# Cross-attention phase: how the gate logits and the attention-value products share PSUM bank 7, and the ordering of PE and DVE around the gate's top-k

A Trainium2 kernel in raw Bass, reviewed for correctness before it was run.

## The reference

~~~python
import numpy as np
import jax
import jax.numpy as jnp
def _softmax(x, axis=-1):
    return jax.nn.softmax(x, axis=axis)
def _gelu(x):
    return jax.nn.gelu(x, approximate=True)
def _silu(x):
    return jax.nn.silu(x)
def _sigmoid(x):
    return jax.nn.sigmoid(x)
def _layernorm(x, axis=-1, eps=1e-05):
    m = jnp.mean(x, axis=axis, keepdims=True)
    v = jnp.var(x, axis=axis, keepdims=True)
    return (x - m) / jnp.sqrt(v + eps)
def _scatter_add(tgt, idx, src, axis=0):
    return tgt.at[idx].add(src)
def _segment_sum(src, seg, n):
    return jax.ops.segment_sum(src, seg, n)
kernel_name = 'mk_decoder_postln_d1_seqx_r8_2612d7'
def setup_inputs(seed: int=0):
    np.random.seed(seed)
    _w = jnp.asarray
    def _rec_inputs():
        import jax
        import jax.numpy as jnp
        _rk = jax.random.key(seed)
        x = -0.0002928 + 1 * jax.random.normal(jax.random.fold_in(_rk, 1), (128, 64, 128), jnp.float32)
        _lenS = 64 - jax.random.randint(jax.random.fold_in(_rk, 7), (128,), 0, max(1, 64 // 4) + 1, jnp.int32)
        _lenS2 = 64 - jax.random.randint(jax.random.fold_in(_rk, 8), (128,), 0, max(1, 64 // 4) + 1, jnp.int32)
        _ctx_1024P = jax.random.normal(jax.random.fold_in(_rk, 11), (128, 16, 128), jnp.float32)
        _ctx_1024c = jax.random.dirichlet(jax.random.fold_in(_rk, 511), 0.3 * jnp.ones((16,), jnp.float32), (128, 64))
        _ctx_1024t = jnp.einsum('bsk,bkd->bsd', _ctx_1024c, _ctx_1024P)
        _ctx_1024t = _ctx_1024t * jax.lax.rsqrt(jnp.mean(jnp.square(_ctx_1024t)) + 1e-12) * 0.953939
        ctx_1024 = -1.39393e-06 + 0.999914 * (_ctx_1024t + 0.3 * jax.random.normal(jax.random.fold_in(_rk, 611), (128, 64, 128), jnp.float32))
        _validS = jnp.arange(64)[None, :] < _lenS[:, None]
        _validS2 = jnp.arange(64)[None, :] < _lenS2[:, None]
        _causal = jnp.tril(jnp.ones((64, 64), dtype=bool))
        mask_BxS2_ik0 = jnp.where(jnp.broadcast_to(_validS2[:, :], (128, 64)), 0, 1).astype(jnp.int32)
        return (x, ctx_1024, mask_BxS2_ik0)
    x, ctx_1024, mask_BxS2_ik0 = _rec_inputs()
    def _L0_attn_setup():
        import jax, jax.numpy as jnp
        import numpy as np
        D_MODEL, N_HEADS, D_FF = (128, 16, 512)
        SCALE = 0.1
        NUM_BITS = 8
        LEVELS = 1 << NUM_BITS
        HALF = LEVELS // 2
        MAX_EXP = 4
        EPS = 1e-05
        def pow2_weight(key, shape, max_exp=MAX_EXP):
            k1, k2 = jax.random.split(key)
            sign = jax.random.randint(k1, shape, -1, 2).astype(jnp.float32)
            e = jax.random.randint(k2, shape, max_exp, max_exp + 4).astype(jnp.float32)
            return sign * jnp.exp2(-e)
        def _layernorm(x, g, b):
            mu = jnp.mean(x, axis=-1, keepdims=True)
            var = jnp.var(x, axis=-1, keepdims=True)
            return (x - mu) * jax.lax.rsqrt(var + EPS) * g + b
        def _lookup_act(x):
            grid = (jnp.arange(LEVELS, dtype=jnp.float32) - HALF) * SCALE
            table = jax.nn.gelu(grid)
            idx = jnp.clip(jnp.round(x / SCALE).astype(jnp.int32) + HALF, 0, LEVELS - 1)
            return table[idx]
        def _linear_attention(x, wq, wk, wv, wo):
            B, S, D = x.shape
            H, Dh = (N_HEADS, D // N_HEADS)
            q = (x @ wq).reshape(B, S, H, Dh)
            k = (x @ wk).reshape(B, S, H, Dh)
            v = (x @ wv).reshape(B, S, H, Dh)
            phi_q = jax.nn.elu(q) + 1.0
            phi_k = jax.nn.elu(k) + 1.0
            kv = jnp.einsum('bshd,bshe->bhde', phi_k, v)
            z = jnp.sum(phi_k, axis=1)
            num = jnp.einsum('bshd,bhde->bshe', phi_q, kv)
            den = jnp.einsum('bshd,bhd->bsh', phi_q, z)[..., None] + 1e-06
            out = (num / den).reshape(B, S, D)
            return out @ wo
        key = jax.random.key(seed)
        ks = jax.random.split(key, 8)
        x = jax.random.normal(ks[0], (4, 256, D_MODEL), dtype=jnp.float32)
        return {'x': x, 'ln1_g': jnp.ones((D_MODEL,), jnp.float32), 'ln1_b': jnp.zeros((D_MODEL,), jnp.float32), 'wq': pow2_weight(ks[1], (D_MODEL, D_MODEL)), 'wk': pow2_weight(ks[2], (D_MODEL, D_MODEL)), 'wv': pow2_weight(ks[3], (D_MODEL, D_MODEL)), 'wo': pow2_weight(ks[4], (D_MODEL, D_MODEL)), 'ln2_g': jnp.ones((D_MODEL,), jnp.float32), 'ln2_b': jnp.zeros((D_MODEL,), jnp.float32), 'w1': pow2_weight(ks[5], (D_MODEL, D_FF)), 'w2': pow2_weight(ks[6], (D_FF, D_MODEL))}
    _L0_attn_all = _L0_attn_setup()
    _L0_attn_in = {k: v for k, v in _L0_attn_all.items() if k in ('ln1_g', 'ln1_b', 'wq', 'wk', 'wv', 'wo', 'ln2_g', 'ln2_b', 'w1', 'w2')}
    del _L0_attn_all
    def _L0_xattn_setup():
        import jax, jax.numpy as jnp
        import numpy as np
        B, S, D, H = (2, 256, 128, 16)
        DK = D // H
        SQRT_DK = DK ** 0.5
        NEG = -1000000000.0
        key = jax.random.key(seed)
        ks = jax.random.split(key, 7)
        scale = 1.0 / np.sqrt(D)
        return {'x': jax.random.normal(ks[0], (B, S, D), jnp.float32), 'encoder_output': jax.random.normal(ks[1], (B, S, D), jnp.float32), 'mask': jax.random.randint(ks[2], (B, S), 0, 2, jnp.int32), 'WQ': jax.random.normal(ks[3], (D, D), jnp.float32) * scale, 'WK': jax.random.normal(ks[4], (D, D), jnp.float32) * scale, 'WV': jax.random.normal(ks[5], (D, D), jnp.float32) * scale, 'WO': jax.random.normal(ks[6], (D, D), jnp.float32) * scale}
    _L0_xattn_all = _L0_xattn_setup()
    _L0_xattn_in = {k: v for k, v in _L0_xattn_all.items() if k in ('WQ', 'WK', 'WV', 'WO')}
    del _L0_xattn_all
    def _L0_ffn_setup():
        import jax, jax.numpy as jnp
        import numpy as np
        E = 8
        K = 2
        D = 128
        B, N = (4, 512)
        DC = 64
        key = jax.random.key(seed)
        ks = jax.random.split(key, 6)
        x = jax.random.normal(ks[0], (B, N, D), jnp.float32)
        cond = jax.random.normal(ks[1], (B, N, DC), jnp.float32)
        mask = jnp.ones((B, N), jnp.float32)
        W_shared = jax.random.normal(ks[2], (D, D), jnp.float32) * 0.02
        W_expert = jax.random.normal(ks[3], (D, D), jnp.float32) * 0.02
        W_gate = jax.random.normal(ks[4], (D, E - 1), jnp.float32) * 0.02
        bias = jnp.zeros((D,), jnp.float32)
        return dict(x=x, cond=cond, mask=mask, W_shared=W_shared, W_expert=W_expert, W_gate=W_gate, bias=bias)
    _L0_ffn_all = _L0_ffn_setup()
    _L0_ffn_in = {k: v for k, v in _L0_ffn_all.items() if k in ('cond', 'mask', 'W_shared', 'W_expert', 'W_gate', 'bias')}
    del _L0_ffn_all
    return {'x': x, 'ctx_1024': ctx_1024, 'mask_BxS2_ik0': mask_BxS2_ik0, 'L0_attn_ln1_g': _L0_attn_in['ln1_g'], 'L0_attn_ln1_b': _L0_attn_in['ln1_b'], 'L0_attn_wq': _L0_attn_in['wq'], 'L0_attn_wk': _L0_attn_in['wk'], 'L0_attn_wv': _L0_attn_in['wv'], 'L0_attn_wo': _L0_attn_in['wo'], 'L0_attn_ln2_g': _L0_attn_in['ln2_g'], 'L0_attn_ln2_b': _L0_attn_in['ln2_b'], 'L0_attn_w1': _L0_attn_in['w1'], 'L0_attn_w2': _L0_attn_in['w2'], 'L0_xattn_WQ': _L0_xattn_in['WQ'], 'L0_xattn_WK': _L0_xattn_in['WK'], 'L0_xattn_WV': _L0_xattn_in['WV'], 'L0_xattn_WO': _L0_xattn_in['WO'], 'L0_ffn_cond': _L0_ffn_in['cond'], 'L0_ffn_mask': _L0_ffn_in['mask'], 'L0_ffn_W_shared': _L0_ffn_in['W_shared'], 'L0_ffn_W_expert': _L0_ffn_in['W_expert'], 'L0_ffn_W_gate': _L0_ffn_in['W_gate'], 'L0_ffn_bias': _L0_ffn_in['bias']}
def reference(x, ctx_1024, mask_BxS2_ik0, L0_attn_ln1_g, L0_attn_ln1_b, L0_attn_wq, L0_attn_wk, L0_attn_wv, L0_attn_wo, L0_attn_ln2_g, L0_attn_ln2_b, L0_attn_w1, L0_attn_w2, L0_xattn_WQ, L0_xattn_WK, L0_xattn_WV, L0_xattn_WO, L0_ffn_cond, L0_ffn_mask, L0_ffn_W_shared, L0_ffn_W_expert, L0_ffn_W_gate, L0_ffn_bias):
    import jax
    import jax.numpy as jnp
    def _L0_attn_ref(x, ln1_g, ln1_b, wq, wk, wv, wo, ln2_g, ln2_b, w1, w2):
        import jax, jax.numpy as jnp
        import numpy as np
        D_MODEL, N_HEADS, D_FF = (128, 16, 512)
        SCALE = 0.1
        NUM_BITS = 8
        LEVELS = 1 << NUM_BITS
        HALF = LEVELS // 2
        MAX_EXP = 4
        EPS = 1e-05
        def pow2_weight(key, shape, max_exp=MAX_EXP):
            k1, k2 = jax.random.split(key)
            sign = jax.random.randint(k1, shape, -1, 2).astype(jnp.float32)
            e = jax.random.randint(k2, shape, max_exp, max_exp + 4).astype(jnp.float32)
            return sign * jnp.exp2(-e)
        def _layernorm(x, g, b):
            mu = jnp.mean(x, axis=-1, keepdims=True)
            var = jnp.var(x, axis=-1, keepdims=True)
            return (x - mu) * jax.lax.rsqrt(var + EPS) * g + b
        def _lookup_act(x):
            grid = (jnp.arange(LEVELS, dtype=jnp.float32) - HALF) * SCALE
            table = jax.nn.gelu(grid)
            idx = jnp.clip(jnp.round(x / SCALE).astype(jnp.int32) + HALF, 0, LEVELS - 1)
            return table[idx]
        def _linear_attention(x, wq, wk, wv, wo):
            B, S, D = x.shape
            H, Dh = (N_HEADS, D // N_HEADS)
            q = (x @ wq).reshape(B, S, H, Dh)
            k = (x @ wk).reshape(B, S, H, Dh)
            v = (x @ wv).reshape(B, S, H, Dh)
            phi_q = jax.nn.elu(q) + 1.0
            phi_k = jax.nn.elu(k) + 1.0
            kv = jnp.einsum('bshd,bshe->bhde', phi_k, v)
            z = jnp.sum(phi_k, axis=1)
            num = jnp.einsum('bshd,bhde->bshe', phi_q, kv)
            den = jnp.einsum('bshd,bhd->bsh', phi_q, z)[..., None] + 1e-06
            out = (num / den).reshape(B, S, D)
            return out @ wo
        x = x + _linear_attention(_layernorm(x, ln1_g, ln1_b), wq, wk, wv, wo)
        h = _layernorm(x, ln2_g, ln2_b)
        x = x + _lookup_act(h @ w1) @ w2
        return x
    def _L0_xattn_ref(x, encoder_output, mask, WQ, WK, WV, WO):
        import jax, jax.numpy as jnp
        import numpy as np
        B, S, D, H = (2, 256, 128, 16)
        DK = D // H
        SQRT_DK = DK ** 0.5
        NEG = -1000000000.0
        b, s, d = x.shape
        q = (x @ WQ).reshape(b, s, H, DK).transpose(0, 2, 1, 3)
        k = (encoder_output @ WK).reshape(b, s, H, DK).transpose(0, 2, 1, 3)
        v = (encoder_output @ WV).reshape(b, s, H, DK).transpose(0, 2, 1, 3)
        scores = jnp.einsum('bhqd,bhkd->bhqk', q, k) / SQRT_DK
        future = jnp.triu(jnp.ones((s, s), jnp.int32), 1)
        m = mask[:, None, :, None] + future[None, None, :, :]
        scores = jnp.where(m != 0, NEG, scores)
        attn = jax.nn.softmax(scores, axis=-1)
        ctx = jnp.einsum('bhqk,bhkd->bqhd', attn, v).reshape(b, s, d)
        return ctx @ WO
    def _L0_ffn_ref(x, cond, mask, W_shared, W_expert, W_gate, bias):
        import jax, jax.numpy as jnp
        import numpy as np
        E = 8
        K = 2
        D = 128
        B, N = (4, 512)
        DC = 64
        b, n, d = x.shape
        T = b * n
        xf = x.reshape(T, d)
        scores = jax.nn.softmax(xf @ W_gate, axis=-1)
        expert_weights, _ = jax.lax.top_k(scores, K)
        expert_weights = expert_weights / expert_weights.sum(-1, keepdims=True)
        expert_indices = (jnp.arange(T * K) % E).reshape(T, K)
        te = expert_indices.reshape(-1)
        w = expert_weights.reshape(-1)
        capacity = K * T // E
        order = jnp.argsort(te, stable=True)
        sorted_e = te[order]
        hist = jnp.bincount(te, length=E)
        starts = jnp.concatenate([jnp.zeros((1,), hist.dtype), jnp.cumsum(hist)[:-1]])
        pos = jnp.arange(T * K) - starts[sorted_e]
        valid = pos < capacity
        dest = jnp.where(valid, sorted_e * capacity + pos, E * capacity)
        tok = order // K
        gathered = jnp.zeros((E * capacity + 1, d), x.dtype).at[dest].set(xf[tok])
        gathered = gathered[:-1]
        y = gathered @ W_expert.T
        contrib = w[order][:, None] * y[jnp.minimum(dest, E * capacity - 1)]
        moe_out = jnp.zeros((T, d), x.dtype).at[tok].add(jnp.where(valid[:, None], contrib, 0.0))
        shared = xf @ W_shared.T
        out = (shared + moe_out + bias).reshape(b, n, d)
        return out
    x = _layernorm(x + _L0_attn_ref(x, L0_attn_ln1_g, L0_attn_ln1_b, L0_attn_wq, L0_attn_wk, L0_attn_wv, L0_attn_wo, L0_attn_ln2_g, L0_attn_ln2_b, L0_attn_w1, L0_attn_w2), axis=-1)
    x = _layernorm(x + _L0_xattn_ref(x, ctx_1024, mask_BxS2_ik0, L0_xattn_WQ, L0_xattn_WK, L0_xattn_WV, L0_xattn_WO), axis=-1)
    x = _layernorm(x + _L0_ffn_ref(x, L0_ffn_cond, L0_ffn_mask, L0_ffn_W_shared, L0_ffn_W_expert, L0_ffn_W_gate, L0_ffn_bias), axis=-1)
    return x
_drawn_inputs = setup_inputs
def setup_inputs(seed=0):
    import zlib
    import numpy as np
    out = dict(_drawn_inputs(seed))
    spreads = {'L0_attn_ln1_g': (1.0, 0.6),
     'L0_attn_ln1_b': (0.0, 0.8),
     'L0_attn_ln2_g': (1.0, 0.6),
     'L0_attn_ln2_b': (0.0, 2.0),
     'L0_ffn_bias': (0.0, 0.1)}
    factors = {'L0_attn_wq': 8.0,
     'L0_attn_wk': 8.0,
     'L0_attn_wv': 6.595,
     'L0_attn_wo': 6.545,
     'L0_ffn_W_gate': 64.0}
    for name, (base, spread) in spreads.items():
        noise = np.random.default_rng([zlib.crc32(name.encode()), seed]).standard_normal(out[name].shape)
        drawn = base * np.exp(spread * noise) if base else spread * noise
        out[name] = jnp.asarray(drawn.astype(out[name].dtype))
    for name, factor in factors.items():
        out[name] = (out[name] * factor).astype(out[name].dtype)
    return out
~~~

## The kernel before

This version failed with a data race:

~~~text
PsumBankConflict: PSUM bank conflict (core 0): PE WRITE(pair3) and the earlier DVE WRITE(pair3) both use PSUM bank 7, partitions 0-31, and nothing orders them: the earlier instruction is DVE instruction #872 and engine PE is only synchronized with DVE instructions through #871. Two engines may not access one 2048-byte PSUM bank within the same 32-partition quadrant at the same time, reads included and whether or not their bytes overlap (here partitions 0-127 on DVE and 0-63 on PE): the bank is one single-ported RAM per partition and the hardware does not arbitrate. On trn2 the NEFF runs to completion and NRT reports TRAINIUM_NC_ERROR_TYPE_PSUM_COLLISION (NRT_EXEC_COMPLETED_WITH_ERR, code 1004), a colliding read can return corrupted data and a colliding Activation or DVE write is mostly dropped; measured for every pairing of a PE write, an Activation read or write and a DVE read or write in one block, clean across quadrants and across banks. Order the two with a semaphore wait, or put them on different banks. (neuron-cc's scheduler fences such pairs, in a pass concourse does not run; Tile serializes the accesses to each PSUM bank.)
Prior Instruction I-5250 : DVE Memset out=[dt.float32@pair3_set+656:[[1024, 128], [1, 32]]] mode=Const constant=4284592614  update:S[pad_ready]++1
[cut]
~~~

Parts that the change does not touch are left out, as marked.

~~~python
from contextlib import ExitStack
import numpy as np
import concourse.bass as bass
from concourse import mybir
F32 = mybir.dt.float32
BF16 = mybir.dt.bfloat16
I32 = mybir.dt.int32
ALU = mybir.AluOpType
ACT = mybir.ActivationFunctionType
AX = mybir.AxisListType
P = 128
B, S, D = 128, 64, 128
H = 16
DH = D // H
FF = 512
NF = FF // P
NT = B * S // P
TG = 4
NG = NT // TG
GW = TG * P
HV = DH + 1
HH = H // 2
FH = D // 2
HDMA = 5
ARENA = 2 * HH * GW
KDMA = 2 * HDMA * 16
NE = 7
TOPW = 8
EPS = 1e-5
DEN_EPS = 1e-6
LEVELS = 256
HALF = LEVELS // 2
QSTEP = 0.1
ROUND = 1.5 * 2.0 ** 23
NEG = -2.0 ** 32
LOWEST = -3.0e38
def decoder_layer(nc, x, ctx, mask, ln1_g, ln1_b, wq, wk, wv, wo, ln2_g, ln2_b, w1, w2,
                  xq, xk, xv, xo, w_shared_t, w_expert_t, w_gate, bias, out):
    es = ExitStack()
    def sb(name, shape, dt=F32):
        return es.enter_context(nc.sbuf_tensor(name, shape, dt))
    def pb(name, shape, dt=F32):
        return es.enter_context(nc.psum_tensor(name, shape, dt))
    def sem(name):
        return es.enter_context(nc.semaphore(name))
# ... lines 46 to 48 left out
    with es:
        X = sb("X", [P, NT, D])
        X1 = sb("X1", [P, NT, D])
        w_q = sb("w_q", [P, D])
        w_kv = sb("w_kv", [P, 2 * D])
# ... lines 54 to 63 left out
        ones_row = sb("ones_row", [1, P])
        mask_i = sb("mask_i", [P, NT], I32)
        row_scale = sb("row_scale", [P, NT])
        ident = sb("ident", [P, P])
        ident_bf = sb("ident_bf", [P, P], BF16)
# ... lines 69 to 125 left out
        with ExitStack() as early_memory:
            arena = early_memory.enter_context(nc.sbuf_tensor("arena", [P, ARENA], F32))
# ... lines 128 to 185 left out
        p_xposed, pT_ready, pv_done = sem("p_xposed"), sem("pT_ready"), sem("pv_done")
        xrec_ready, xatt_ready, xatt_xposed, xattT_ready = (sem(n) for n in
            ("xrec_ready", "xatt_ready", "xatt_xposed", "xattT_ready"))
        xproj_done, y1_ready, y2_xposed, y2T_ready = (sem(n) for n in
            ("xproj_done", "y1_ready", "y2_xposed", "y2T_ready"))
        pad_ready, logits_done, wsum_ready = sem("pad_ready"), sem("logits_done"), sem("wsum_ready")
        z_ready, z_xposed, zT_ready = sem("z_ready"), sem("z_xposed"), sem("zT_ready")
        moe_done, moe_ready = sem("moe_done"), sem("moe_ready")
        top_ready, topd_ready, tope_ready, gate_step = (sem(n) for n in
            ("top_ready", "topd_ready", "tope_ready", "gate_step"))
        block = es.enter_context(nc.Block())
        def after(eng, semaphore, count):
# ... lines 198 to 203 left out
        def next_phase(s):
            return s + 2 - NG if isinstance(s, int) and NG <= s + 2 < NG + 2 else None
        def pipeline(eng, step, first=-1, last=NG):
            for s in range(first, last + 1):
# ... lines 208 to 272 left out
        ALL_WEIGHTS = 16 * len(weights)
# ... lines 274 to 316 left out
        def _(pool):
# ... lines 318 to 382 left out
            def copy_y(g, p):
                pool.wait_ge(ln_a.done, g + 1)
                pool.wait_ge(h2_xposed, NG - 1 if isinstance(g, int) and g == 0 else NG)
                after(pool, y_xposed, g - 1)
                apart(pool)
# ... lines 388 to 439 left out
        def _(act):
# ... lines 441 to 527 left out
            def phase3(s, p, slots=range(TG)):
                nxt, prev, q = s + 1, s - 1, 1 - p
                for t in slots:
                    if t == 0 and exists(nxt):
# ... lines 532 to 545 left out
                    if t == 0 and exists(s - 2):
                        act.wait_ge(topd_ready, s - 1)
                        nc.scalar.activation(top_e[:, :, :], top_d[:, :, :], ACT.Exp)\
                            .then_inc(tope_ready, 1)
                    if t == 0 and exists(prev):
                        act.wait_ge(xatt_xposed, prev + 1)
                        after(act, xproj_done, prev)
                        nc.scalar.activation(attT[:, :], bank(6), ACT.Copy).then_inc(xattT_ready, 1)
                    if exists(s) if t < TG - 1 else exists(nxt):
                        probabilities(s * TG + t + 1, (t + 1) % 2)
                    if t == 1 and exists(nxt):
# ... lines 557 to 573 left out
                    if t == 2 and exists(s - 2):
                        act.wait_ge(moe_done, s - 1)
                        after(act, ln_c.done, s - 3)
                        nc.scalar.activation(moe_s[p][:, :, :].rearrange("p t d -> p (t d)"), bank(5),
                                             ACT.Copy).then_inc(moe_ready, 1)
                    if t == 2 and exists(prev):
                        act.wait_ge(y2_xposed, prev + 1)
                        after(act, moe_done, prev - 1)
                        nc.scalar.activation(y2T[q][:, :], bank(6), ACT.Copy).then_inc(y2T_ready, 1)
            pipeline(act, phase1, last=NG - 2)
            act.wait_ge(w_loaded, ALL_WEIGHTS)
# ... lines 585 to 600 left out
        def _(dve):
# ... lines 602 to 617 left out
                                        ALU.is_equal, ALU.mult).then_inc(const_dve, 1)
                dve.wait_ge(const_ready, 3)
                nc.vector.tensor_copy(ident_bf[:, :], ident[:, :]).then_inc(const_dve, 1)
                nc.vector.tensor_tensor(w_moe[:, 0:D], w_moe[:, 0:D], ident[:, :], ALU.add)\
                    .then_inc(const_dve, 1)
                nc.vector.tensor_copy(causal_bf[:, :], causal[:, :, :].rearrange("p h k -> p (h k)"))\
                    .then_inc(const_dve, 1)
            def statistics2(g, p):
                dve.wait_ge(x1_ready, g + 1)
                used = (ln1.done, NG - 1 + g) if isinstance(g, int) and g < 2 \
                    else (ln2.done, g - 1)
                ln_statistics(dve, ln2, g, lambda t: X1[:, g * TG + t, :], stats, mv[p], *used)
            def rows2(g, p):
                ln_rows(dve, ln2, g, lambda t: X1[:, g * TG + t, :], lambda t: xn[p][:, t, :],
                        mv[p], rstd[p])
            def kv_sum(n, t):
                dve.wait_ge(kvsum_done, n + 1)
                after(dve, num_done, n - 1)
                nc.vector.tensor_tensor(
                    kv_m[t % 2][:, :, :],
                    bank(2 + t % 2)[:, 0:2 * H * HV].rearrange("p (b c) -> p b c", b=2),
                    head_mask[:, :, :].rearrange("p h e -> p (h e)").unsqueeze(1)
                    .broadcast_to([P, 2, H * HV]), ALU.mult).then_inc(kvm_ready, 1)
            def attend(s, p, half):
                k = s * 2 + half
                dve.wait_ge(num_done, k * 2 + 2)
                if half == 0:
                    after(dve, att_xposed, s - 1)
                src = bank(5)[:, 0:2 * H * HV].rearrange("p (c e) -> p c e", e=HV)
                nc.vector.tensor_scalar(den[:, :], src[:, :, DH], DEN_EPS, None, ALU.add)\
                    .then_inc(den_ready, 1)
                dve.wait_ge(den_ready, k + 1)
                nc.vector.reciprocal(rec[:, :], den[:, :]).then_inc(rec_ready, 1)
                dve.wait_ge(rec_ready, k + 1)
                nc.vector.tensor_tensor(
                    att[p][:, 2 * half:2 * half + 2, :].rearrange("p t (h e) -> p (t h) e", e=DH),
                    src[:, :, 0:DH], rec[:, :].unsqueeze(2).broadcast_to([P, 2 * H, DH]),
                    ALU.mult).then_inc(att_ready, 1)
            def phase1(s, p):
                g, q, r = s + 1, 1 - p, s - 2
                if exists(s):
                    kv_sum(s * TG, 0)
                    kv_sum(s * TG + 1, 1)
                if exists(s + 2) and not early(s):
                    statistics1(s + 2, p)
                if next_phase(s) is not None:
                    statistics2(next_phase(s), p)
                if exists(s):
                    kv_sum(s * TG + 2, 2)
                    kv_sum(s * TG + 3, 3)
                    attend(s, p, 0)
                if exists(s + 2) and not early(s):
                    rows1(s + 2, p)
                if next_phase(s) == 0:
                    after(dve, xn_xposed, NG - 1)
                    rows2(0, 0)
                if exists(g):
                    dve.wait_ge(expk_ready, g + 1)
                    nc.vector.tensor_scalar(expqk[q][:, 1, :], expqk[q][:, 1, :], 1.0, None, ALU.min)\
                        .then_inc(mink_ready, 1)
                    dve.wait_ge(mink_ready, g + 1)
                    dve.wait_ge(v_ready, g + 1)
                    kv = pair[3][:, :, :].rearrange("p a (t c) -> p (a t) c", c=2 * D)
                    nc.vector.scalar_tensor_tensor(
                        phi_k[q][:, :, :], kv[:, :, 0:D], 1.0,
                        expqk[q][:, 1, :].rearrange("p (t d) -> p t d", d=D), ALU.add, ALU.max)\
                        .then_inc(phik_ready, 1)
                if exists(s):
                    attend(s, p, 1)
                if exists(g):
                    dve.wait_ge(expq_ready, g + 1)
                    after(dve, num_done, g * TG - TG)
                    nc.vector.scalar_tensor_tensor(phi_q[q][:, :], bank(1), 1.0, expqk[q][:, 0, :],
                                                   ALU.add, ALU.max).then_inc(phiq_ready, 1)
            def quantise(k, f):
                dve.wait_ge(rnd_ready, k + 1)
                after(dve, gel_ready, k - 1)
                nc.vector.tensor_scalar(lev[f % 2][:, :], rnd[f % 2][:, :], ROUND, -float(HALF),
                                        ALU.subtract, ALU.max).then_inc(low_ready, 1)
                dve.wait_ge(low_ready, k + 1)
                nc.vector.tensor_scalar(lev[f % 2][:, :], lev[f % 2][:, :], HALF - 1.0, None,
                                        ALU.min).then_inc(lev_ready, 1)
            def phase2(s, p):
                g, q, r = s + 1, 1 - p, s - 1
                if exists(s):
                    for f in range(NF // 2):
                        quantise(s * NF + f, f)
                if exists(g):
                    after(dve, h2_xposed, g - 1)
                    rows2(g, q)
                if exists(s):
                    for f in range(NF // 2, NF):
                        quantise(s * NF + f, f)
                if exists(s + 2) and not early(s):
                    statistics2(s + 2, p)
                if exists(r):
                    dve.wait_ge(down_done, r + 1)
                    dve.wait_ge(xs_ready, r + 1)
                    nc.vector.tensor_tensor(X[:, tiles(r), :], X[:, tiles(r), :],
                                            bank(6 + q).rearrange("p (t d) -> p t d", d=D), ALU.add)\
                        .then_inc(ysum_ready, 1)
                    dve.wait_ge(ysum_ready, r + 1)
                    ln_statistics(dve, ln_a, r, lambda t: X[:, r * TG + t, :], stats_b, mv_b,
                                  ln_a.offs, r * 2)
            def xattend(n, p, t):
                dve.wait_ge(pv_done, n + 1)
                src = bank(7)[:, 0:H * HV].rearrange("p (h e) -> p h e", e=HV)
                nc.vector.reciprocal(rec[:, 0:H], src[:, :, DH]).then_inc(xrec_ready, 1)
                dve.wait_ge(xrec_ready, n + 1)
                nc.vector.tensor_tensor(att[p][:, t, :].rearrange("p (h e) -> p h e", e=DH),
                                        src[:, :, 0:DH],
                                        rec[:, 0:H].unsqueeze(2).broadcast_to([P, H, DH]),
                                        ALU.mult).then_inc(xatt_ready, 1)
            def shift(n, par):
                dve.wait_ge(s_done, n + 1)
                scores = pair[par][:, :, :].rearrange("p a (h k) -> p (a h) k", k=S)
                nc.vector.tensor_reduce(neg_max[par][:, :], scores, AX.X, ALU.max, negate=True)\
                    .then_inc(max_ready, 1)
                dve.wait_ge(max_ready, n + 1)
                after(dve, p_xposed, n - 1)
                for half in range(2):
                    heads = slice(HH * half, HH * (half + 1))
                    nc.vector.tensor_tensor(
                        s_sub[par][:, 512 * half:512 * (half + 1)].rearrange("p (h k) -> p h k", k=S),
                        scores[:, heads, :],
                        neg_max[par][:, heads].unsqueeze(2).broadcast_to([P, HH, S]),
                        ALU.add).then_inc(sub_ready, 1)
            def gate_top(g):
                dve.wait_ge(logits_done, g + 1)
                after(dve, topd_ready, g)
                for t in range(TG):
                    last = nc.vector.max(top[:, t, :], logits[:, t, :])
                last.then_inc(top_ready, 1)
                dve.wait_ge(top_ready, g + 1)
                nc.vector.tensor_tensor(top_d[:, :, :], top[:, :, :],
                                        top[:, :, 0:1].broadcast_to([P, TG, TOPW]),
                                        ALU.subtract).then_inc(topd_ready, 1)
            def gate_weights(g):
                dve.wait_ge(tope_ready, g + 1)
                step = 0
                def chain(op):
                    nonlocal step
                    step += 1
                    op.then_inc(gate_step, 1)
                    dve.wait_ge(gate_step, g * 6 + step)
                chain(nc.vector.tensor_reduce(top_z[:, :], top_e[:, :, :], AX.X, ALU.add))
                chain(nc.vector.reciprocal(top_s[:, :], top_z[:, :]))
                chain(nc.vector.tensor_tensor(top_p[:, :, :], top_e[:, :, 0:2],
                                              top_s[:, :].unsqueeze(2).broadcast_to([P, TG, 2]),
                                              ALU.mult))
                chain(nc.vector.tensor_tensor(top_z[:, :], top_p[:, :, 0], top_p[:, :, 1], ALU.add))
                chain(nc.vector.reciprocal(top_s[:, :], top_z[:, :]))
                chain(nc.vector.tensor_tensor(top_w[:, :, :], top_p[:, :, :],
                                              top_s[:, :].unsqueeze(2).broadcast_to([P, TG, 2]),
                                              ALU.mult))
                after(dve, z_ready, g)
                nc.vector.tensor_tensor(top_sum[:, :], top_w[:, :, 0], top_w[:, :, 1], ALU.add)\
                    .then_inc(wsum_ready, 1)
            def phase3(s, p, slots=range(TG)):
                prev, old, q = s - 1, s - 2, 1 - p
                for t in slots:
                    if exists(s) if t < TG - 1 else exists(s + 1):
                        shift(s * TG + t + 1, (t + 1) % 2)
                    if t == 1 and exists(prev):
                        dve.wait_ge(xproj_done, prev + 1)
                        nc.vector.tensor_tensor(X[:, tiles(prev), :], X[:, tiles(prev), :],
                                                bank(6).rearrange("p (t d) -> p t d", d=D), ALU.add)\
                            .then_inc(y1_ready, 1)
                        dve.wait_ge(y1_ready, prev + 1)
                        ln_statistics(dve, ln_b, prev, lambda t: X[:, prev * TG + t, :],
                                      stats_b, mv_b, ln_b.done, prev)
                    if t == 3 and exists(old):
                        dve.wait_ge(moe_ready, old + 1)
                        ln_statistics(dve, ln_c, old, lambda t: moe_s[p][:, t, :], stats_c, mv_c,
                                      ln_c.offs, old)
                    if t == 0 and exists(old):
                        gate_weights(old)
                    if exists(s):
                        if t == 0:
                            after(dve, xatt_xposed, s - 1)
                        xattend(s * TG + t, p, t)
                    if t == 3 and exists(prev):
                        gate_top(prev)
            pipeline(dve, phase1, last=NG - 2)
            phase1(NG - 1, 1)
            constants()
            phase1(NG, 0)
            phase1(NG + 1, 1)
            pipeline(dve, phase2, first=0, last=NG - 1)
            phase3(-1, 1, slots=(0, 1))
            phase2(NG, 0)
            phase3(-1, 1, slots=(2, 3))
            nc.vector.memset(bank(7)[:, H * HV:H * HV + TG * TOPW], LOWEST).then_inc(pad_ready, 1)
            dve.wait_ge(ln_a.offs, 2 * NG)
            pipeline(dve, phase3, first=0, last=NG + 1)
        @block.tensor
        def _(pe):
            pe.wait_ge(w1_loaded, PHASE1_WEIGHTS)
            pe.wait_ge(const_ready, 1)
            def transposes(src, dst, done):
                for t in range(TG):
                    last = nc.tensor.transpose(dst[:, P * t:P * (t + 1)], src[:, t, :], ident[:, :])
                last.then_inc(done, 1)
            def kv_products(s, p, t):
                n = s * TG + t
                if t == 0:
                    pe.wait_ge(phik_ready, s + 1)
                    pe.wait_ge(v_ready, s + 1)
                after(pe, kvm_ready, n - 1)
                nc.tensor.matmul(bank(2 + t % 2)[:, 0:2 * H * HV], phi_k[p][:, t, :],
                                 v_ext[p][:, t, :, :].rearrange("p b c -> p (b c)"),
                                 start=True, stop=True).then_inc(kvsum_done, 1)
            def numerators(s, p, t):
                pe.wait_ge(kvm_ready, s * TG + t + 1)
                if t == 0:
                    pe.wait_ge(phiq_ready, s + 1)
                if t % 2 == 0:
                    after(pe, att_ready, s * 2 + t // 2)
                for b in range(2):
                    last = nc.tensor.matmul(
                        bank(5)[b * S:(b + 1) * S, H * HV * (t % 2):H * HV * (t % 2 + 1)],
                        phi_q[p][:, P * t + b * S:P * t + (b + 1) * S], kv_m[t % 2][:, b, :],
                        start=True, stop=True)
                last.then_inc(num_done, 1)
            def xpose_rows(g, p):
                pe.wait_ge(ln1.done, g + 1)
                after(pe, hT_ready, g)
                transposes(xn[p], bank(0), xn_xposed)
            xpose_rows(0, 0)
            def phase1(s, p):
                g, q, r = s + 1, 1 - p, s - 1
                if exists(s):
                    kv_products(s, p, 0)
                    kv_products(s, p, 1)
                if exists(g):
                    pe.wait_ge(hT_ready, g + 1)
                    after(pe, phik_ready, g)
                    for t in range(TG):
                        last = nc.tensor.matmul(
                            pair[3][:, t // 2, 2 * D * (t % 2):2 * D * (t % 2 + 1)],
                            hT[q][:, P * t:P * (t + 1)], w_kv[:, :], start=True, stop=True)
                    last.then_inc(kv_done, 1)
                if exists(s):
                    numerators(s, p, 0)
                    kv_products(s, p, 2)
                    kv_products(s, p, 3)
                    numerators(s, p, 1)
                if exists(g):
                    after(pe, phiq_ready, g)
                    nc.tensor.matmul(bank(1), w_q[:, :], hT[q][:, :], start=True, stop=True)\
                        .then_inc(q_done, 1)
                if exists(r):
                    pe.wait_ge(att_ready, r * 2 + 2)
                    after(pe, projsb_ready, r)
                    transposes(att[q], bank(4), att_xposed)
                if exists(s):
                    numerators(s, p, 2)
                    numerators(s, p, 3)
                if exists(r):
                    pe.wait_ge(attT_ready, r + 1)
                    for t in range(TG):
                        last = nc.tensor.matmul(bank(4)[:, P * t:P * (t + 1)],
                                                attT[:, P * t:P * (t + 1)], w_o[:, :],
                                                start=True, stop=True)
                    last.then_inc(proj_done, 1)
                if exists(s + 2):
                    xpose_rows(s + 2, p)
            def up(s, p, f):
                after(pe, rnd_ready, s * NF - NF + f + 1)
                nc.tensor.matmul(bank(2 + f), w_1[:, P * f:P * (f + 1)], hT[p][:, :],
                                 start=True, stop=True).then_inc(up_done, 1)
            def phase2(s, p, blocks=range(NF)):
                g, q, r = s + 1, 1 - p, s - 1
                if exists(s):
                    pe.wait_ge(h2T_ready, s + 1)
                    for f in blocks:
                        if isinstance(s, int) and s == 0 and f == 2:
                            pe.wait_ge(projsb_ready, NG)
                        up(s, p, f)
                for t in range(TG):
                    if t == 2 and exists(g):
                        pe.wait_ge(ln2.done, g + 1)
                        after(pe, h2T_ready, g)
                        transposes(xn[q], bank(0), h2_xposed)
                    if exists(r):
                        if t == 0:
                            pe.wait_ge(gel_ready, r * NF + NF)
                            after(pe, ysum_ready, r - 1)
                        for f in range(NF):
                            last = nc.tensor.matmul(bank(6 + q)[:, P * t:P * (t + 1)],
                                                    gel[:, q, f, P * t:P * (t + 1)], w_2[:, f, :],
                                                    start=(f == 0), stop=(f == NF - 1))
                if exists(r):
                    last.then_inc(down_done, 1)
            def scores(n, t, p):
                after(pe, pT_ready, n - 1)
                for half in range(2):
                    rows = slice(half * FH, (half + 1) * FH)
                    for b in range(2):
                        keys = slice((2 * t + b) * S, (2 * t + b + 1) * S)
                        nc.tensor.matmul(pair[t % 2][b * S:(b + 1) * S, half, :],
                                         qT[p][rows, keys], k_exp[p][rows, :, keys],
                                         start=True, stop=False)
                for half in range(2):
                    rows = slice(half * FH, (half + 1) * FH)
                    for b in range(2):
                        last = nc.tensor.matmul(pair[t % 2][b * S:(b + 1) * S, half, :],
                                                ident_bf[rows, rows], causal_bf[rows, :],
                                                start=False, stop=True)
                last.then_inc(s_done, 1)
            def turn_probabilities(n, t):
                flat = pair[t % 2][:, :, :].rearrange("p a c -> p (a c)")
                for i in range(HH):
                    if i % (HH // 2) == 0:
                        pe.wait_ge(exp_ready, n * 2 + (2 * i) // HH + 1)
                    last = nc.tensor.transpose(flat[:, P * i:P * (i + 1)],
                                               s_sub[t % 2][:, P * i:P * (i + 1)], ident[:, :])
                last.then_inc(p_xposed, 1)
            def weigh_values(n, t, p):
                pe.wait_ge(pT_ready, n + 1)
                after(pe, xatt_ready, n)
                for i in range(HH):
                    for b in range(2):
                        last = nc.tensor.matmul(
                            bank(7)[b * S:(b + 1) * S, 2 * HV * i:2 * HV * (i + 1)],
                            pT[t % 2][:, P * i + b * S:P * i + (b + 1) * S],
                            v2[p][:, 2 * t + b, i, :, :].rearrange("p h e -> p (h e)"),
                            start=True, stop=True)
                last.then_inc(pv_done, 1)
            def project_qk(src, w, dst, done):
                nc.tensor.matmul(dst, w[:, :], src[:, :], start=True, stop=True).then_inc(done, 1)
            def project_v():
                for u in range(2 * TG):
                    for h in range(2):
                        last = nc.tensor.matmul(bank(4)[h * S:(h + 1) * S, FH * u:FH * (u + 1)],
                                                cT[:, S * u:S * (u + 1)],
                                                w_xv[:, FH * h:FH * (h + 1)],
                                                start=True, stop=True)
                last.then_inc(xv_done, 1)
            def gate_logits(g, p):
                pe.wait_ge(pad_ready, 1)
                after(pe, topd_ready, g)
                for t in range(TG):
                    last = nc.tensor.matmul(logits[:, t, 0:NE], y2T[p][:, P * t:P * (t + 1)],
                                            w_moe[:, 2 * D:], start=True, stop=True)
                last.then_inc(logits_done, 1)
            def moe(g, p):
                pe.wait_ge(zT_ready, g + 1)
                nc.tensor.matmul(bank(5), ones_row[:, :],
                                 bias_row[:, :].unsqueeze(1).broadcast_to([1, TG, D]),
                                 start=True, stop=False)
                for t in range(TG):
                    tokens = slice(P * t, P * (t + 1))
                    nc.tensor.matmul(bank(5)[:, tokens], y2T[p][:, tokens], w_moe[:, 0:D],
                                     start=False, stop=False)
                    last = nc.tensor.matmul(bank(5)[:, tokens], zT[:, tokens], w_moe[:, D:2 * D],
                                            start=False, stop=True)
                last.then_inc(moe_done, 1)
            def phase3(s, p, slots=range(TG)):
                g, q, r = s + 1, 1 - p, s - 1
                for t in slots:
                    if t == 0 and exists(g):
                        after(pe, moe_ready, s - 2)
                        after(pe, k_ready, g)
                        pe.wait_ge(ctx_loaded[q], (g - q) * 8 + 16)
                        transposes(ctx_in[q], bank(5), c_xposed)
                    if t < TG - 1 and exists(s):
                        scores(s * TG + t + 1, t + 1, p)
                    if t == TG - 1 and exists(g):
                        pe.wait_ge(kexp_ready, g + 1)
                        pe.wait_ge(kexp_loaded[q], (g - q) * (KDMA // 2) + KDMA)
                        pe.wait_ge(q_ready, g + 1)
                        scores(g * TG, 0, q)
                    if t == 0 and exists(g):
                        after(pe, v2_ready, g)
                        pe.wait_ge(y_copied, g + 1)
                        transposes(y_in[q], bank(4), y_xposed)
                    if exists(s):
                        turn_probabilities(s * TG + t, t)
                    if t == 1 and exists(r):
                        pe.wait_ge(xattT_ready, r + 1)
                        for u in range(TG):
                            last = nc.tensor.matmul(bank(6)[:, P * u:P * (u + 1)],
                                                    attT[:, P * u:P * (u + 1)], w_xo[:, :],
                                                    start=True, stop=True)
                        last.then_inc(xproj_done, 1)
                    if t == 2 and exists(g):
                        pe.wait_ge(q_ready, g + 1)
                        project_v()
                    if t == 3 and exists(r):
                        pe.wait_ge(y2T_ready, r + 1)
                        gate_logits(r, q)
                    if t == 2 and exists(s - 2):
                        moe(s - 2, p)
                    if t == 0 and exists(g):
                        pe.wait_ge(cT_ready, g + 1)
                        project_qk(cT, w_xk, bank(5), xk_done)
                    if t == 0 and exists(r):
                        pe.wait_ge(xatt_ready, r * TG + TG)
                        after(pe, y2T_ready, s - 1)
                        transposes(att[q], bank(6), xatt_xposed)
                    if t == 1 and exists(g):
                        pe.wait_ge(yT_ready, g + 1)
                        project_qk(yT, w_xq, bank(4), xq_done)
                    if t == 1 and exists(s - 2):
                        pe.wait_ge(z_ready, s - 1)
                        if exists(g):
                            pe.wait_ge(k_ready, g + 1)
                        transposes(z, bank(5), z_xposed)
                    if exists(s):
                        if t == 0:
                            pe.wait_ge(v2_ready, s + 1)
                        weigh_values(s * TG + t, t, p)
                    if t == 2 and exists(r):
                        pe.wait_ge(ln_b.done, r + 1)
                        transposes(y2[q], bank(6), y2_xposed)
            pipeline(pe, phase1, last=NG - 2)
            phase2(-1, 1)
            phase1(NG - 1, 1)
            pe.wait_ge(w_loaded, ALL_WEIGHTS)
            pe.wait_ge(kvm_ready, NG * TG)
            pe.wait_ge(h2T_ready, 1)
            up(0, 0, 0)
            up(0, 0, 1)
            phase1(NG, 0)
            pe.wait_ge(att_ready, 2 * NG)
            phase2(0, 0, blocks=(2, 3))
            pipeline(pe, phase2, first=1, last=NG - 1)
            pe.wait_ge(rnd_ready, NF * NG)
            pe.wait_ge(const_ready, 3)
            pe.wait_ge(const_dve, 4)
            phase3(-1, 1, slots=(0, 1))
            phase2(NG, 0)
            phase3(-1, 1, slots=range(2, TG))
            pe.wait_ge(ysum_ready, NG)
            pipeline(pe, phase3, first=0, last=NG + 1)
_ORDER = ["x", "ctx_1024", "mask_BxS2_ik0", "L0_attn_ln1_g", "L0_attn_ln1_b", "L0_attn_wq",
          "L0_attn_wk", "L0_attn_wv", "L0_attn_wo", "L0_attn_ln2_g", "L0_attn_ln2_b",
          "L0_attn_w1", "L0_attn_w2", "L0_xattn_WQ", "L0_xattn_WK", "L0_xattn_WV", "L0_xattn_WO",
          "L0_ffn_W_shared", "L0_ffn_W_expert", "L0_ffn_W_gate", "L0_ffn_bias"]
def kernel(**inputs):
    import concourse.bacc as bacc
    from concourse.bass_utils import run_bass_kernel_spmd
    a = {n: np.asarray(inputs[n]) for n in _ORDER}
    tokens, width = a["x"].shape[0] * a["x"].shape[1], a["x"].shape[2]
    a["x"] = a["x"].reshape(tokens, width)
    a["ctx_1024"] = a["ctx_1024"].reshape(tokens, width)
    a["mask_BxS2_ik0"] = a["mask_BxS2_ik0"].reshape(tokens // P, P).T
    for n in ("L0_attn_ln1_g", "L0_attn_ln1_b", "L0_attn_ln2_g", "L0_attn_ln2_b"):
        a[n] = a[n].reshape(width, 1)
    for n in ("L0_ffn_W_shared", "L0_ffn_W_expert"):
        a[n] = a[n].T
    a["L0_xattn_WV"] = a["L0_xattn_WV"].reshape(width, H // 2, 2, DH).transpose(0, 2, 1, 3) \
        .reshape(width, width)
    nc = bacc.Bacc("TRN2", target_bir_lowering=False, num_devices=1)
    arrays, args = {}, []
    for n in _ORDER:
        v = np.ascontiguousarray(a[n])
        arrays[f"in_{n}"] = v
        args.append(nc.dram_tensor(f"in_{n}", v.shape, mybir.dt.from_np(v.dtype),
                                   kind="ExternalInput").ap())
    args.append(nc.dram_tensor("out_rows", (tokens, width), F32, kind="ExternalOutput").ap())
    decoder_layer(nc, *args)
    r = run_bass_kernel_spmd(nc, [arrays], core_ids=[0])
    return r.results[0]["out_rows"].reshape(inputs["x"].shape)
~~~

## The change

The change orders every use of PSUM bank 7 in the third phase, where the attention output and the gate logits with their padding share one bank. PE now waits for the padding memset once, before the phase-3 pipeline starts. It issues the gate logits immediately before the last value product of a step, after the previous attention output has been consumed. DVE takes the gate's top values before it normalises that last slot, so the existing `xatt_ready` count also covers the gate's reads and replaces the old `topd_ready` wait.

~~~diff
--- before.py
+++ after.py
@@ -794,10 +794,12 @@
                         gate_weights(old)
                     if exists(s):
                         if t == 0:
                             after(dve, xatt_xposed, s - 1)
+                        if t == 3 and exists(prev):
+                            gate_top(prev)
                         xattend(s * TG + t, p, t)
-                    if t == 3 and exists(prev):
+                    elif t == 3 and exists(prev):
                         gate_top(prev)
             pipeline(dve, phase1, last=NG - 2)
             phase1(NG - 1, 1)
             constants()
@@ -954,10 +956,9 @@
                                                 w_xv[:, FH * h:FH * (h + 1)],
                                                 start=True, stop=True)
                 last.then_inc(xv_done, 1)
             def gate_logits(g, p):
-                pe.wait_ge(pad_ready, 1)
-                after(pe, topd_ready, g)
+                after(pe, xatt_ready, (g + 1) * TG + TG - 1 if exists(g + 1) else NT)
                 for t in range(TG):
                     last = nc.tensor.matmul(logits[:, t, 0:NE], y2T[p][:, P * t:P * (t + 1)],
                                             w_moe[:, 2 * D:], start=True, stop=True)
                 last.then_inc(logits_done, 1)
@@ -1003,11 +1004,8 @@
                         last.then_inc(xproj_done, 1)
                     if t == 2 and exists(g):
                         pe.wait_ge(q_ready, g + 1)
                         project_v()
-                    if t == 3 and exists(r):
-                        pe.wait_ge(y2T_ready, r + 1)
-                        gate_logits(r, q)
                     if t == 2 and exists(s - 2):
                         moe(s - 2, p)
                     if t == 0 and exists(g):
                         pe.wait_ge(cT_ready, g + 1)
@@ -1023,8 +1021,11 @@
                         pe.wait_ge(z_ready, s - 1)
                         if exists(g):
                             pe.wait_ge(k_ready, g + 1)
                         transposes(z, bank(5), z_xposed)
+                    if t == 3 and exists(r):
+                        pe.wait_ge(y2T_ready, r + 1)
+                        gate_logits(r, q)
                     if exists(s):
                         if t == 0:
                             pe.wait_ge(v2_ready, s + 1)
                         weigh_values(s * TG + t, t, p)
@@ -1048,8 +1049,9 @@
             pe.wait_ge(const_dve, 4)
             phase3(-1, 1, slots=(0, 1))
             phase2(NG, 0)
             phase3(-1, 1, slots=range(2, TG))
+            pe.wait_ge(pad_ready, 1)
             pe.wait_ge(ysum_ready, NG)
             pipeline(pe, phase3, first=0, last=NG + 1)
 _ORDER = ["x", "ctx_1024", "mask_BxS2_ik0", "L0_attn_ln1_g", "L0_attn_ln1_b", "L0_attn_wq",
           "L0_attn_wk", "L0_attn_wv", "L0_attn_wo", "L0_attn_ln2_g", "L0_attn_ln2_b",
~~~

## The check

The check is the build for the chip, then a run in the instruction-level simulator with its race detector on. The run must end, and the outputs must be finite and agree with the reference within bounds. The ways it can end:

A. it passes
B. a data race: two accesses to the same memory (SBUF, PSUM or DRAM) that nothing orders, a PSUM bank conflict among them
C. a semaphore race: a wait that different increments can meet, or an increment or clear that is not ordered with a wait and can change what the wait sees
D. deadlock or hang: instructions wait on each other for ever, whether the build finds the cycle, the simulator stops, or the run times out
E. NaN or inf turns up in an output or on the way
F. wrong values: finite, but they differ from the reference by more than the check allows
G. a read of memory that was never written or still holds another tile's data, or an access out of bounds
H. the build refuses the kernel: no space, an operand or instruction that the hardware rules do not allow, or a check of the builder such as low-precision accumulation
I. the chip stops the program with an error

## The review, before the run

Bank 7 holds two things in phase 3. Columns 0 to 143 hold the output of `weigh_values`. Columns 144 to 175 hold `logits`, whose eighth columns keep the padding. The PSUM page of the Trainium skill says a PE write and a VectorE read of one bank and quadrant collide even on disjoint columns. Every PE/DVE pair on this bank therefore needs an order.

**Padding memset against the first value product.** `pe.wait_ge(pad_ready, 1)` now stands before PE's phase-3 pipeline, so the reported pair is closed. There is no cycle. DVE's memset follows `shift(0, 0)`, which needs `scores(0, 0, q)`, and PE issues that in `phase3(-1, …)` ahead of the new wait. The memset also follows DVE's wait on `down_done` for group 15, which used bank 7.

**Logits write against earlier attention reads.** `gate_logits(g)` runs in step s = g+1 and waits for `xatt_ready` ≥ 4s+3. That is `xattend(4s+2)`, the last attention read before it. For g = 15 the count is NT = 64, which covers all of them. Safe.

**Logits write against the previous top-k.** The `topd_ready` wait is gone. `gate_top(g-1)` precedes `xattend(4g+3)` on DVE, and the new count is beyond that. Safe.

**Next step's value product against the top-k.** `weigh_values(4s+4)` waits for `xatt_ready` ≥ 4s+4. DVE signals that in `xattend(4s+3)`, now after `gate_top(s-1)`. Safe.

**The same step's last value product against the top-k.** This is the place that deserves the least trust. Take s = 1, t = 3.
- PE issues `gate_logits(0, q)`, which raises `logits_done` to 1, then goes straight to `weigh_values(7, …)`.
- That function waits only for `pT_ready` ≥ 8 and `after(pe, xatt_ready, n)` with n = 7. The count 7 comes from `xattend(6)` in slot 2.
- DVE, once `logits_done` reaches 1, runs four `nc.vector.max(top[:, t, :], logits[:, t, :])` reads of bank 7, and only afterwards `xattend(7)`.
- So PE writes bank 7 on both partition halves while DVE may be reading all 128 partitions of it. The count of 7 was reached before `gate_top(0)` started.

`pT_ready` is the only other candidate for an order. DVE's visible code never raises it and Pool cannot read PSUM, so it must come from ACT's copy of the transposed probabilities. ACT's visible wait on the gate is `act.wait_ge(topd_ready, s - 1)` at t = 0, which in step 1 is not even active. In step s it covers `gate_top(s-2)`, not `gate_top(s-1)`. Its `probabilities` call at t = 3 depends on `shift`, which DVE issues before `gate_top`. The ACT copy itself is in omitted lines. It would have to sit in the next step, after the wait for the top values, to help, and the slot structure makes that unlikely.

The reverse order is missing too. If the write comes first, DVE has synchronised with PE only through `logits_done`, which precedes `weigh_values(7)`. The detector can report the pair whichever runs first. A wait on `top_ready` or `topd_ready` before the slot-3 value product would close it.

**Deadlock.** PE's slot-3 `scores` and `turn_probabilities` come before `gate_logits`. `y2T_ready` follows from slot 2, and `xattend(4s+2)` needs only `weigh_values(4s+2)`. DVE's `gate_top` needs only the logits. No cycle found.

**Drain steps.** At s = 16 the `elif` runs `gate_top(15)` once. At s = 17 neither branch runs. Counts of `logits_done`, `top_ready` and `topd_ready` end at 16.

**Values.** The logits matmuls write columns 0 to 6 of each group of eight, so LOWEST stays in the eighth. A `start=True` in the bank clears bits, not data, and no accumulation group is open across it. Shapes and dtypes are unchanged.

Chances: A 8%, B 85%, C 1%, D 2%, E 0.5%, F 2%, G 0.5%, H 0.5%, I 0.5%.

Forecast: B

## The result

The version failed with a data race.

~~~text
PsumBankConflict: PSUM bank conflict (core 0): PE WRITE(pair3) and the earlier DVE READ(pair3) both use PSUM bank 7, partitions 0-31, and nothing orders them: the earlier instruction is DVE instruction #923 and engine PE is only synchronized with DVE instructions through #916. Two engines may not access one 2048-byte PSUM bank within the same 32-partition quadrant at the same time, reads included and whether or not their bytes overlap (here partitions 0-127 on DVE and 0-63 on PE): the bank is one single-ported RAM per partition and the hardware does not arbitrate. On trn2 the NEFF runs to completion and NRT reports TRAINIUM_NC_ERROR_TYPE_PSUM_COLLISION (NRT_EXEC_COMPLETED_WITH_ERR, code 1004), a colliding read can return corrupted data and a colliding Activation or DVE write is mostly dropped; measured for every pairing of a PE write, an Activation read or write and a DVE read or write in one block, clean across quadrants and across banks. Order the two with a semaphore wait, or put them on different banks. (neuron-cc's scheduler fences such pairs, in a pass concourse does not run; Tile serializes the accesses to each PSUM bank.)
Prior Instruction I-5346 : DVE Max out=[dt.float32@top_set+24:[[32, 128], [1, 8]]] in=[dt.float32@pair3_set+680:[[1024, 128], [1, 8]]]  update:S[top_ready]++1
Current Instruction I-8516 :  PE Matmult wait:S[xatt_ready]>=7 out=[dt.float32@pair3_set+512:[[1024, 64], [1, 18]]] in=[dt.float32@v21_set+864:[[1152, 128], [1, 18]], dt.float32@gel_set+3072:[[4096, 128], [1, 64]]] start_tensor_calc=True stop_tensor_calc=True tile_size=(128, 64) tile_position=(0, 0) 
~~~

## The repair

A later version passed the same check. Against the failing version:

~~~diff
--- before.py
+++ after.py
@@ -738,18 +738,19 @@
                 for half in range(2):
                     heads = slice(HH * half, HH * (half + 1))
                     nc.vector.tensor_tensor(
                         s_sub[par][:, 512 * half:512 * (half + 1)].rearrange("p (h k) -> p h k", k=S),
                         scores[:, heads, :],
                         neg_max[par][:, heads].unsqueeze(2).broadcast_to([P, HH, S]),
                         ALU.add).then_inc(sub_ready, 1)
             def gate_top(g):
                 dve.wait_ge(logits_done, g + 1)
+                dve.wait_ge(pv_done, min((g + 2) * TG, NT))
                 after(dve, topd_ready, g)
                 for t in range(TG):
                     last = nc.vector.max(top[:, t, :], logits[:, t, :])
                 last.then_inc(top_ready, 1)
                 dve.wait_ge(top_ready, g + 1)
                 nc.vector.tensor_tensor(top_d[:, :, :], top[:, :, :],
                                         top[:, :, 0:1].broadcast_to([P, TG, TOPW]),
                                         ALU.subtract).then_inc(topd_ready, 1)
             def gate_weights(g):
@@ -958,23 +959,22 @@
                 last.then_inc(xv_done, 1)
             def gate_logits(g, p):
                 after(pe, xatt_ready, (g + 1) * TG + TG - 1 if exists(g + 1) else NT)
                 for t in range(TG):
                     last = nc.tensor.matmul(logits[:, t, 0:NE], y2T[p][:, P * t:P * (t + 1)],
                                             w_moe[:, 2 * D:], start=True, stop=True)
                 last.then_inc(logits_done, 1)
             def moe(g, p):
                 pe.wait_ge(zT_ready, g + 1)
-                nc.tensor.matmul(bank(5), ones_row[:, :],
-                                 bias_row[:, :].unsqueeze(1).broadcast_to([1, TG, D]),
-                                 start=True, stop=False)
                 for t in range(TG):
                     tokens = slice(P * t, P * (t + 1))
+                    nc.tensor.matmul(bank(5)[:, tokens], ones_row[:, :], bias_row[:, :],
+                                     start=True, stop=False)
                     nc.tensor.matmul(bank(5)[:, tokens], y2T[p][:, tokens], w_moe[:, 0:D],
                                      start=False, stop=False)
                     last = nc.tensor.matmul(bank(5)[:, tokens], zT[:, tokens], w_moe[:, D:2 * D],
                                             start=False, stop=True)
                 last.then_inc(moe_done, 1)
             def phase3(s, p, slots=range(TG)):
                 g, q, r = s + 1, 1 - p, s - 1
                 for t in slots:
                     if t == 0 and exists(g):
~~~

## Which parts matter

Each of these was run through the same check:

- only the part of the repair at lines 967 to 972 (from `nc.tensor.matmul(bank(5), ones_row[:, :],`) of the failing version: failed with a data race, as before

## Why

**The fault.** Bank 7 carries the value products in columns 0 to 143 and `logits` from column 144. The changed code puts `gate_logits(r, q)` on PE directly before `weigh_values(s * TG + t, t, p)` in slot 3. On DVE, `gate_top(prev)` comes directly before that slot's `xattend`. Nothing orders that value product against the gate's reads.

Count it at s = 1, t = 3, so g = 0 and n = 7.

1. PE's `gate_logits(0, …)` waits for `xatt_ready` ≥ (0+1)·4+3 = 7. That count is the end of `xattend(6)` in slot 2. It then raises `logits_done` to 1.
2. PE goes on to `weigh_values(7, …)`, which waits for `pT_ready` and again for `xatt_ready` ≥ 7, already met.
3. DVE sees `logits_done` and issues four `nc.vector.max(top[:, t, :], logits[:, t, :])`. These reads come after count 7, and only `xattend(7)`, later still, would give PE count 8.

The message agrees in detail.
- The PE instruction waits `S[xatt_ready]>=7` and writes 18 columns of 64 partitions at `pair3_set+512`. That is i = 0, b = 0 of the value product.
- The DVE read is at +680 = 512 + 144 + 24, which is `logits` at t = 3. Its output `top_set+24` is the fourth maximum.
- PE is synchronised through #916, and the read is #923. If #916 is the multiply of `xattend(6)`, then `shift(8)` gives one reduction and two additions, #917 to #919. The four maxima are #920 to #923.

The removed lines had not ordered this pair either. The old `after(pe, topd_ready, g)` covered only the previous group's top-k. In the version before, though, `gate_top` stood after `xattend`, whose `dve.wait_ge(pv_done, n + 1)` put the gate's reads behind the slot's value product. Moving `gate_top` ahead of `xattend` lost that order.

**What removes it.** The line is `dve.wait_ge(pv_done, min((g + 2) * TG, NT))` in `gate_top`. For g = 0 it waits for 8, which is the completion of `weigh_values(7)`. In general step s = g+1 ends its slot 3 at pv_done = 4g+8 = (g+2)·TG. The `min` caps g = 15 at 64, because step 16 has no value products.

This is a cure. DVE reads only after PE's write has finished. PE's next write to the bank waits for the `xatt_ready` count that `xattend` raises after `gate_top`. The wait closes no cycle: of DVE's reads of the bank, the awaited value product needs none later than `xattend(4g+6)`, which DVE issues in slot 2, and the repaired version ran to its end. It should also cost little, because `xattend` in the same slot needs the same `pv_done` count.

**What has nothing to do with it.** The `moe` hunk splits the wide bias matmul on bank 5 into one per tile. Run alone, it failed with a data race, as before. It touches another bank, and `moe` first runs in step 2, after the reported trip.

**Not settled.** The `pv_done` line without the `moe` hunk was not run. The failing run stopped before the first `moe`, so no run above shows how the old form behaves. By the skill's PSUM page both forms should add correctly: the old one opens the whole bank once, and the new one finishes each tile's group before the next `start=True`.

## On a chip

Yes, if the two accesses overlap in time: the Trainium skill's PSUM page measured a TensorE write against a VectorE read of one bank and quadrant, disjoint columns included, as raising `PSUM_COLLISION` with status 1004. Colliding reads mostly got wrong data there, less of it for smaller footprints than a whole-bank read, and here that could corrupt the gate's top values. No run on a chip is shown, so how often these particular instructions would meet is not known.

## The review in hindsight

The review forecast B and named the pair that the tool reported: slot 3's value product at s = 1 against the four `nc.vector.max` reads of `gate_top(0)`. The deciding step was "The count 7 comes from `xattend(6)` in slot 2", set beside the fact that DVE issues `gate_top` before `xattend(7)`. The tool's `wait:S[xatt_ready]>=7` is that count.

The doubt it left open was `pT_ready`, set in omitted lines. The message settles it, since PE knew DVE only through #916. The quoted code narrows the question too: an order that puts the reads first can come only from a PE wait between `gate_logits` and the value product, because `gate_top` itself waits for `logits_done`. The quoted waits there are `pT_ready` and `xatt_ready`.

Its proposed cure, a PE wait on `top_ready` or `topd_ready` before the slot-3 value product, was not run. The repair that passed orders the pair the other way, by making DVE wait for `pv_done`.

The review did not notice that the version before had this order through `xattend` ahead of `gate_top`, and that the change itself removed it. It also did not mention that the `xattend` next in line already waits for the same count.

## What to carry to other kernels

When two kinds of data share one PSUM bank, list every access to the bank in each engine's program order and look for a semaphore order for each pair on different engines that shares a 32-partition quadrant; disjoint columns do not help. When an instruction is moved ahead of another, check which waits of the one it passed had been protecting it: here the `pv_done` wait inside `xattend` had kept the gate's reads behind the value product. A count that proves the previous reader finished says nothing about a reader that the engine released a moment earlier.
